# A change to a kernel

A Trainium2 kernel in raw Bass. Each change is traced through the code before it is run; then its result is given, and at the end why.

## The inputs

From the reference program:

~~~python
kernel_name = 'mk_decoder_preln_d1_seqx_r4_97a3f2'
~~~

The reference program's inputs, by name, type and shape:

~~~text
x: float32 [32, 112, 256]
ctx_1024: float32 [32, 375, 256]
L0_attn_wq: float32 [256, 8, 128]
L0_attn_wk: float32 [256, 8, 128]
L0_attn_wv: float32 [256, 8, 128]
L0_attn_wo: float32 [8, 128, 256]
L0_ffn_w1: float32 [1024, 256]
L0_ffn_b1: float32 [1024]
L0_ffn_w2: float32 [256, 1024]
L0_ffn_b2: float32 [256]
~~~

## The kernel

This version passes the check below.

~~~python
from contextlib import ExitStack
from typing import Any, NamedTuple
import numpy as np
import concourse.bass as bass
from concourse import mybir
F32 = mybir.dt.float32
F16 = mybir.dt.float16
F32R = mybir.dt.float32r
BF16 = mybir.dt.bfloat16
I16 = mybir.dt.int16
ACT = mybir.ActivationFunctionType
ALU = mybir.AluOpType
AX_X = mybir.AxisListType.X
P = 128
BANK = 512
SLOTS = 4
UNROLL = 4
LN_EPS, RMS_EPS = 1e-5, 1e-6
QK_SCALE = 1.0 / 128.0
QK_LIFT = 32.0
GELU_C0 = float(np.sqrt(2.0 / np.pi))
GELU_C1 = GELU_C0 * 0.044715
ACT_FRAC, W_FRAC = 16.0, 64.0
Q_MIN, Q_MAX = -128.0, 127.0
ROTARY_BASE = 2500
class Batch(NamedTuple):
    base: Any
    off: int
    def plus(self, d):
        return Batch(self.base, self.off + d)
    def inside(self, total):
        return not isinstance(self.base, int) or 0 <= self.base + self.off < total
    def has(self, d):
        return not isinstance(self.base, int) or self.base + self.off - d >= 0
FIRST, SECOND, THIRD = Batch(0, -1), Batch(0, 0), Batch(0, 1)
def done(j):
    return j.base + j.off + 1
def half(j, n):
    return (j.base + j.off) * 2 + n + 1
def landed(j):
    return j.base * (16 // SLOTS) + 16 * (j.off // SLOTS) + 16
def decoder_layer(nc, x, ctx_rows, wq, wk, wv, wo, w1, b1, w2, b2, tables, out):
    B, T, M = x.shape
    S = ctx_rows.shape[1]
    _, H, D = wq.shape
    HD = H * D
    F = w1.shape[0]
    MC = M // P
    FC = F // P
    SC = 3
    SP = S // SC
    HH = H // 2
    HALF = D // 2
    VW = D + 1
    OH = BANK // VW
    assert S == SC * SP and D == P and HH * T <= BANK and SP <= P and B % UNROLL == 0 and UNROLL % SLOTS == 0
    with ExitStack() as stack:
        def sb(name, shape, dt=F32):
            return stack.enter_context(nc.sbuf_tensor(name, shape, dt))
        def sem(name):
            return stack.enter_context(nc.semaphore(name))
        ident = sb("ident", [P, P])
        ident_b = sb("ident_b", [P, P], BF16)
        cos_t = sb("cos_t", [T, D])
        sin_t = sb("sin_t", [T, D])
        nhalf = sb("nhalf", [T, H])
        ln_eps = sb("ln_eps", [T, 1])
        rms_eps = sb("rms_eps", [T, H])
        w_raw = sb("w_raw", [P, MC, 3, HD])
        wqkv_hi = sb("wqkv_hi", [P, MC, 3, HD], F32R)
        wqkv_lo = sb("wqkv_lo", [P, MC, 3, HD], F32R)
        place = w_raw[:, :, :, :].rearrange("p c w n -> p (c w n)")
        wo_raw = place[:, 0:H * M].rearrange("p (h m) -> p h m", h=H)
        w1_raw = place[:, 2 * HD:4 * HD].rearrange("p (c m) -> p c m", c=FC)
        w2_raw = place[:, 4 * HD:6 * HD].rearrange("p (c f) -> p c f", c=MC)
        w1_q = place[:, 2 * HD:3 * HD].bitcast(BF16).rearrange("p (c m) -> p c m", c=FC)
        w2_q = place[:, 4 * HD:5 * HD].bitcast(BF16).rearrange("p (c f) -> p c f", c=MC)
        p_sb = place[0:T, 3 * HD:3 * HD + H * T]
        on = place[0:T, 5 * HD:6 * HD]
        wo_hi = sb("wo_hi", [P, H, M], F32R)
        wo_lo = sb("wo_lo", [P, H, M], F32R)
        w1T = sb("w1T", [P, MC, FC, P], BF16)
        w2T = sb("w2T", [P, FC, M], BF16)
        b1_raw = sb("b1_raw", [P, FC])
        b1_int = sb("b1_int", [P, FC], I16)
        b1_clip = sb("b1_clip", [P, FC])
        b1_col = sb("b1_col", [P, FC])
        b2_raw = sb("b2_raw", [T, M])
        b2_int = sb("b2_int", [T, M], I16)
        b2_clip = sb("b2_clip", [T, M])
        b2_rows = sb("b2_rows", [T, M])
        x_in = sb("x_in", [T, SLOTS, M])
        ctx_in = sb("ctx_in", [SP, 2, SC, M])
        ctx_hi = sb("ctx_hi", [SP, SC, M], F32R)
        ctx_lo = sb("ctx_lo", [SP, SC, M], F32R)
        stat = [sb(f"stat{n}", [T, 6]) for n in range(3)]
        mv = [sb(f"mv{n}", [T, 2]) for n in range(3)]
        ve = [sb(f"ve{n}", [T, 1]) for n in range(3)]
        rstd = [sb(f"rstd{n}", [T, 1]) for n in range(3)]
        wait_cell = sb("wait_cell", [1, 3])
        pool_cell = sb("pool_cell", [1, 1])
        xn1 = sb("xn1", [T, M])
        xnT_hi = sb("xnT_hi", [P, MC, T], F32R)
        xnT_lo = sb("xnT_lo", [P, MC, T], F32R)
        sq = sb("sq", [T, 2, HD])
        turn_c = sb("turn_c", [T, 2, HD])
        turn_s = sb("turn_s", [T, 2, HD])
        ss = sb("ss", [T, 2, H])
        ms = sb("ms", [T, 2, H])
        rms = sb("rms", [T, 2, H])
        qkn = sb("qkn", [T, 2, HD])
        qkT_hi = sb("qkT_hi", [P, 2, H * T], F16)
        qkT_lo = sb("qkT_lo", [P, 2, H * T], F16)
        v_sb = sb("v_sb", [T, H, VW])
        rden = sb("rden", [T, H])
        oT_hi = sb("oT_hi", [P, H, T], F32R)
        oT_lo = sb("oT_lo", [P, H, T], F32R)
        x2 = sb("x2", [T, 2, M])
        xn2 = sb("xn2", [T, M])
        xn2T = sb("xn2T", [P, MC, T])
        ctxT = sb("ctxT", [P, MC, S])
        h_sq = sb("h_sq", [SP, SC * T])
        h_t = sb("h_t", [SP, SC * T])
        g = sb("g", [SP, SC * T])
        g_hi = sb("g_hi", [SP, SC, T], F32R)
        g_lo = sb("g_lo", [SP, SC, T], F32R)
        x3 = sb("x3", [T, M])
        x3b = sb("x3b", [T, M])
        xq_int = sb("xq_int", [T, M], I16)
        xq = sb("xq", [T, M], BF16)
        xqT = sb("xqT", [P, MC, T], BF16)
        f_int = sb("f_int", [P, FC * T], I16)
        f_q = sb("f_q", [P, FC, T], BF16)
        y_all = sb("y_out", [P, SLOTS, M])
        y_out = y_all[0:T]
        w1_int = sb("w1_int", [P, FC, M], I16)
        w2_int = y_all[:, :, :].rearrange("p a m -> p (a m)").bitcast(I16).rearrange("p (c f) -> p c f", c=MC)
        psum = stack.enter_context(nc.psum_tensor("psum", [P, 8, BANK], F32))
        def bank(n, width, dt=F32):
            return psum[:, n, 0:width] if dt == F32 else psum[:, n, :].bitcast(dt)[:, 0:width]
        qT_ps, kT_ps = psum[:, 0:2, 0:HH * T], psum[:, 2:4, 0:HH * T]
        q_ps, k_ps, v_ps = psum[0:T, 4:6, :], psum[0:T, 2:4, :], psum[0:T, 0:2, :]
        s_ps = psum[0:T, 0:2, 0:HH * T]
        o_ps = psum[0:T, 4:7, 0:OH * VW]
        oT_ps = psum[:, 2:4, 0:HH * T]
        y_ps = bank(6, M)[0:T]
        xn2T_ps = bank(6, MC * T)
        h_ps = bank(7, SC * T)[0:SP]
        ctx_ps = bank(7, M)[0:T]
        xqT_ps = bank(7, MC * T, BF16)
        f_ps = psum[:, 4:6, 0:FC // 2 * T]
        f2_ps = bank(7, M)[0:T]
        ctxT_ps = psum[:, 0:2, 0:S]
        xnT_ps = bank(0, MC * T)
        table_in, wo_in, w1_in, w2_in, b_in = map(sem, ("table_in", "wo_in", "w1_in", "w2_in", "b_in"))
        qkv_in = [sem(f"w{n}{c}_in") for n in "qkv" for c in range(MC)]
        x_landed = [sem(f"x_landed{s}") for s in range(SLOTS)]
        ctx_landed = [sem(f"ctx_landed{s}") for s in range(SLOTS)]
        out_stored = [sem(f"out_stored{s}") for s in range(SLOTS)]
        ident_b_done, const_done, w_hi_done, w_lo_done, wo_done = map(sem, (
            "ident_b_done", "const_done", "w_hi_done", "w_lo_done", "wo_done"))
        w_int_done, w_q_done, wT_ready, wT_copied, b_int_done, b_clip_done, b_done = map(sem, (
            "w_int_done", "w_q_done", "wT_ready", "wT_copied", "b_int_done", "b_clip_done", "b_done"))
        xnT_ready, q_ready, k_ready, v_ready, qT_ready, kT_ready, s_ready, o_ready = map(sem, (
            "xnT_ready", "q_ready", "k_ready", "v_ready", "qT_ready", "kT_ready", "s_ready", "o_ready"))
        oT_ready, y_ready, xn2T_ready, ctxT_ready, h_ready, ctxout_ready, xqT_ready, f_ready, f2_ready = map(sem, (
            "oT_ready", "y_ready", "xn2T_ready", "ctxT_ready", "h_ready", "ctxout_ready", "xqT_ready", "f_ready", "f2_ready"))
        xnT_hi_done, q_copied, q_squared, k_copied, k_squared, v_copied, qT_hi_done, kT_hi_done = map(sem, (
            "xnT_hi_done", "q_copied", "q_squared", "k_copied", "k_squared", "v_copied", "qT_hi_done", "kT_hi_done"))
        qT_lo_done, kT_lo_done = sem("qT_lo_done"), sem("kT_lo_done")
        exp_done, p_done, oT_hi_done, xn2T_copied, ctxT_copied, h_squared, tanh_done, xqT_copied, f_int_done = map(sem, (
            "exp_done", "p_done", "oT_hi_done", "xn2T_copied", "ctxT_copied", "h_squared", "tanh_done", "xqT_copied", "f_int_done"))
        stat_done = [sem(f"stat_done{n}") for n in range(3)]
        mv_done = [sem(f"mv_done{n}") for n in range(3)]
        ve_done = [sem(f"ve_done{n}") for n in range(3)]
        rstd_done = [sem(f"rstd_done{n}") for n in range(3)]
        xn1_done, xnT_lo_done, q_summed, k_summed, q_cos_done, k_cos_done, q_sin_done, k_sin_done, q_turned, k_turned = map(sem, (
            "xn1_done", "xnT_lo_done", "q_summed", "k_summed", "q_cos_done", "k_cos_done", "q_sin_done", "k_sin_done", "q_turned", "k_turned"))
        q_ms_done, k_ms_done, q_rms_done, k_rms_done, q_normed, k_normed, rden_done, on_done = map(sem, (
            "q_ms_done", "k_ms_done", "q_rms_done", "k_rms_done", "q_normed", "k_normed", "rden_done", "on_done"))
        oT_lo_done, x2_done, xn2_done, h_u_done, g_done, x3_done = map(sem, (
            "oT_lo_done", "x2_done", "xn2_done", "h_u_done", "g_done", "x3_done"))
        g_hi_done, g_lo_done, ctx_hi_done, ctx_lo_done = map(sem, (
            "g_hi_done", "g_lo_done", "ctx_hi_done", "ctx_lo_done"))
        x3b_done, xq_int_done, xq_done, f_q_done, out_done = map(sem, (
            "x3b_done", "xq_int_done", "xq_done", "f_q_done", "out_done"))
        N_TABLES = 3
        qk_summed, qk_turned = (q_summed, k_summed), (q_turned, k_turned)
        cos_done, sin_done = (q_cos_done, k_cos_done), (q_sin_done, k_sin_done)
        qk_ms_done, qk_rms_done, qk_normed = (q_ms_done, k_ms_done), (q_rms_done, k_rms_done), (q_normed, k_normed)
        qk_copied, qk_squared = (q_copied, k_copied), (q_squared, k_squared)
        def iterations(eng, body):
            end = B - UNROLL
            for i in (FIRST, SECOND, THIRD):
                body(i)
            for n in range(2, UNROLL):
                body(Batch(0, n))
            with eng.Fori(1, end // UNROLL) as turn:
                base = eng.snap(turn * UNROLL)
                for u in range(UNROLL):
                    body(Batch(base, u))
            for n in range(end, B + 3):
                body(Batch(0, n))
        block = stack.enter_context(nc.Block())
        @block.sync
        def _(sp):
            def load_x(j):
                sp.dma_start(x_in[:, j.off % SLOTS, :], x_at(j)).then_inc(x_landed[j.off % SLOTS], 16)
            def load_ctx(j):
                sp.dma_start(ctx_in[:, j.off % 2], ctx_at(j)).then_inc(ctx_landed[j.off % SLOTS], 16)
            def x_at(j):
                return x[bass.ds(j.base + j.off, 1)].rearrange("o t m -> (o t) m")
            def ctx_at(j):
                return ctx_rows[bass.ds(j.base + j.off, 1)].rearrange("o (p c) m -> (o p) c m", c=SC)
            load_x(Batch(0, 0))
            for src, dst in ((tables[0:P, 0:P], ident[:, :]), (tables[P:P + T, 0:D], cos_t[:, :]),
                             (tables[P + T:P + 2 * T, 0:D], sin_t[:, :])):
                sp.dma_start(dst, src).then_inc(table_in, 16)
            for n, w in enumerate((wq, wk, wv)):
                for c in range(MC):
                    sp.dma_start(w_raw[:, c, n, :],
                                 w[c * P:(c + 1) * P].rearrange("p h d -> p (h d)")).then_inc(qkv_in[n * MC + c], 16)
            load_x(Batch(0, 1))
            sp.dma_start(b1_raw[:, :], b1.rearrange("(p c) -> p c", c=FC)).then_inc(b_in, 16)
            sp.dma_start(b2_raw[:, :], b2.rearrange("(o f) -> o f", o=1).broadcast_to([T, M])).then_inc(b_in, 16)
            load_ctx(Batch(0, 0))
            sp.wait_ge(w_lo_done, 3 * MC)
            sp.dma_start(w1_raw, w1.rearrange("(p c) m -> p c m", c=FC)).then_inc(w1_in, 16)
            sp.dma_start(w2_raw, w2.rearrange("(c p) f -> p c f", p=P)).then_inc(w2_in, 16)
            sp.dma_start(wo_raw, wo.rearrange("h d m -> d h m")).then_inc(wo_in, 16)
            for n in range(1, SLOTS):
                if n > 1:
                    load_x(Batch(0, n))
                else:
                    load_ctx(Batch(0, n))
            def body(i):
                b, d = i.plus(-1), i.plus(-3)
                if d.inside(B):
                    sp.wait_ge(out_done, done(d))
                    sp.dma_start(out[bass.ds(d.base + d.off, 1)].rearrange("o t m -> (o t) m"),
                                 y_out[:, d.off % SLOTS, :]).then_inc(out_stored[d.off % SLOTS], 16)
                nxt = b.plus(2)
                if b.inside(B) and nxt.inside(B):
                    sp.wait_ge(ctxT_ready, done(b))
                    sp.wait_ge(ctx_lo_done, done(b))
                    load_ctx(nxt)
                nxt = b.plus(SLOTS)
                if b.inside(B) and nxt.inside(B):
                    sp.wait_ge(x2_done, done(b))
                    load_x(nxt)
            iterations(sp, body)
            for s in range(SLOTS):
                sp.wait_ge(out_stored[s], 16 * (B // SLOTS))
        @block.gpsimd
        def _(pool):
            pool.memset(nhalf[:, :], -0.5).then_inc(const_done, 1)
            pool.memset(ln_eps[:, :], LN_EPS).then_inc(const_done, 1)
            pool.memset(rms_eps[:, :], RMS_EPS / QK_LIFT ** 2).then_inc(const_done, 1)
            pool.memset(v_sb[:, :, D:VW], 1.0).then_inc(const_done, 1)
            pool.memset(pool_cell[:, :], 0.0).then_inc(const_done, 1)
            pool.wait_ge(const_done, 5)
            pool.wait_ge(table_in, 16 * N_TABLES)
            def carry_wait():
                pool.tensor_tensor(pool_cell[:, :], pool_cell[:, :], pool_cell[:, :], ALU.mult)
            def root(n, j):
                if n < 2:
                    pool.wait_ge(mv_done[n], done(j))
                    pool.tensor_tensor(ve[n][:, :], mv[n][:, 1:2], ln_eps[:, :], ALU.add).then_inc(ve_done[n], 1)
                pool.wait_ge(ve_done[n], done(j))
                pool.tensor_tensor(rstd[n][:, :], ve[n][:, :], nhalf[:, 0:1], ALU.pow).then_inc(rstd_done[n], 1)
            def rms_root(w, j):
                pool.wait_ge(qk_summed[w], done(j))
                pool.tensor_tensor(ms[:, w, :], ss[:, w, :], rms_eps[:, :], ALU.add).then_inc(qk_ms_done[w], 1)
                pool.wait_ge(qk_ms_done[w], done(j))
                pool.tensor_tensor(rms[:, w, :], ms[:, w, :], nhalf[:, 0:H], ALU.pow).then_inc(qk_rms_done[w], 1)
            def split_g(j):
                pool.wait_ge(g_hi_done, done(j))
                pool.tensor_tensor(g_lo[:, :, :].rearrange("s c t -> s (c t)"), g[:, :],
                                   g_hi[:, :, :].rearrange("s c t -> s (c t)").bitcast(F32),
                                   ALU.subtract).then_inc(g_lo_done, 1)
            def split_ctx(j):
                pool.wait_ge(ctx_hi_done, done(j))
                pool.tensor_tensor(ctx_lo[:, :, :], ctx_in[:, j.off % 2], ctx_hi[:, :, :].bitcast(F32),
                                   ALU.subtract).then_inc(ctx_lo_done, 1)
            def add_b2(j):
                pool.wait_ge(x3_done, done(j))
                pool.tensor_tensor(x3b[:, :], x3[:, :], b2_rows[:, :], ALU.add).then_inc(x3b_done, 1)
            def mask_later_keys(j):
                pool.wait_ge(exp_done, done(j))
                carry_wait()
                p = p_sb.rearrange("k (h t) -> k h t", h=H)
                pool.affine_select(out=p, in_=p, compare_op=ALU.is_ge, fill=0.0, base=0,
                                   pattern=[[0, H], [1, T]], channel_multiplier=-1).then_inc(p_done, 1)
            def body(i):
                a, b, c, d, n, m = i, i.plus(-1), i.plus(-2), i.plus(-3), i.plus(1), i.plus(2)
                A, B_, C, D_, N, M_ = (j.inside(B) for j in (a, b, c, d, n, m))
                if i is FIRST:
                    root(0, n)
                if B_:
                    mask_later_keys(b)
                if A:
                    rms_root(0, a)
                if C:
                    split_g(c)
                if C:
                    root(2, c)
                if A:
                    rms_root(1, a)
                if B_:
                    split_ctx(b)
                if C:
                    add_b2(c)
                if B_:
                    root(1, b)
                if M_:
                    root(0, m)
            iterations(pool, body)
        @block.vector
        def _(dve):
            def fixed(out_, in_):
                return dve.tensor_scalar(out_, in_, Q_MAX, Q_MIN, ALU.min, ALU.max)
            dve.wait_ge(table_in, 16 * N_TABLES)
            dve.tensor_copy(ident_b[:, :], ident[:, :]).then_inc(ident_b_done, 1)
            def layer_stats(*norms):
                for n, rows, j in norms:
                    dve.bn_stats(stat[n][:, :], rows).then_inc(stat_done[n], 1)
                for n, rows, j in norms:
                    dve.wait_ge(stat_done[n], done(j))
                    dve.memset(wait_cell[:, n:n + 1], 0.0)
                    dve.bn_aggr(mv[n][:, :], stat[n][:, :]).then_inc(mv_done[n], 1)
                    if n == 2:
                        dve.wait_ge(mv_done[n], done(j))
                        dve.tensor_scalar(ve[n][:, :], mv[n][:, 1:2], LN_EPS, 1.0 / ACT_FRAC ** 2,
                                          ALU.add, ALU.mult).then_inc(ve_done[n], 1)
            def x_rows(j):
                return 0, x_in[:, j.off % SLOTS, :], j
            def x2_rows(j):
                return 1, x2[:, j.off % 2, :], j
            def wait_x(j):
                dve.wait_ge(x_landed[j.off % SLOTS], landed(j))
            def normalise_x(j):
                dve.wait_ge(rstd_done[0], done(j))
                dve.tensor_scalar(xn1[:, :], x_in[:, j.off % SLOTS, :], mv[0][:, 0:1], rstd[0][:, 0:1],
                                  ALU.subtract, ALU.mult).then_inc(xn1_done, 1)
            def split_xnT(j):
                dve.wait_ge(xnT_hi_done, done(j))
                dve.tensor_tensor(xnT_lo[:, :, :].rearrange("p c t -> p (c t)"), xnT_ps,
                                  xnT_hi[:, :, :].rearrange("p c t -> p (c t)").bitcast(F32),
                                  ALU.subtract).then_inc(xnT_lo_done, 1)
            def split_projection(n):
                for c in range(MC):
                    dve.wait_ge(w_hi_done, n * MC + c + 1)
                    dve.tensor_tensor(wqkv_lo[:, c, n, :], w_raw[:, c, n, :], wqkv_hi[:, c, n, :].bitcast(F32),
                                      ALU.subtract).then_inc(w_lo_done, 1)
            def clip_weights(n):
                dve.wait_ge(w_int_done, n + 1)
                fixed((w1_q, w2_q)[n], (w1_int[:, :, :], w2_int)[n]).then_inc(w_q_done, 1)
            def fixed_biases():
                dve.wait_ge(b_in, 32)
                dve.tensor_scalar(b1_int[:, :], b1_raw[:, :], W_FRAC, None, ALU.mult).then_inc(b_int_done, 1)
                dve.tensor_scalar(b2_int[:, :], b2_raw[:, :], W_FRAC, None, ALU.mult).then_inc(b_int_done, 1)
                dve.wait_ge(b_int_done, 2)
                fixed(b1_clip[:, :], b1_int[:, :]).then_inc(b_clip_done, 1)
                fixed(b2_clip[:, :], b2_int[:, :]).then_inc(b_clip_done, 1)
                dve.wait_ge(b_clip_done, 2)
                dve.tensor_scalar(b1_col[:, :], b1_clip[:, :], ACT_FRAC / W_FRAC, None, ALU.mult).then_inc(b_done, 1)
                dve.tensor_scalar(b2_rows[:, :], b2_clip[:, :], 1.0 / W_FRAC, None, ALU.mult).then_inc(b_done, 1)
            def split_wo():
                dve.wait_ge(wo_done, 1)
                dve.tensor_tensor(wo_lo[:, :, :], wo_raw, wo_hi[:, :, :].bitcast(F32), ALU.subtract).then_inc(wo_done, 1)
            def normalise_x2(j):
                dve.wait_ge(rstd_done[1], done(j))
                dve.tensor_scalar(xn2[:, :], x2[:, j.off % 2, :], mv[1][:, 0:1], rstd[1][:, 0:1],
                                  ALU.subtract, ALU.mult).then_inc(xn2_done, 1)
            def sum_squares(w, j, hs=slice(0, H)):
                dve.wait_ge(qk_squared[w], done(j))
                return dve.tensor_reduce(ss[:, w, hs], heads(sq[:, w, :])[:, hs, :], AX_X, ALU.add)
            def heads(ap):
                return ap.rearrange("t (h d) -> t h d", h=H)
            def turn_cos(w, j):
                dve.wait_ge(qk_squared[w], done(j))
                dve.tensor_tensor(turn_c[:, w, :].rearrange("t (b h d) -> t b h d", b=2, d=D),
                                  (q_ps, k_ps)[w].rearrange("t b (h d) -> t b h d", d=D),
                                  cos_t[:, :].unsqueeze(1).unsqueeze(1).broadcast_to([T, 2, HH, D]),
                                  ALU.mult).then_inc(cos_done[w], 1)
            def turn_sin(w, j):
                halves = (q_ps, k_ps)[w].rearrange("t b (h two f) -> t (b h) two f", two=2, f=HALF)[:, :, ::-1, :]
                table = sin_t[:, :].rearrange("t (two f) -> t two f", two=2).unsqueeze(1).broadcast_to([T, H, 2, HALF])
                dve.tensor_tensor(turn_s[:, w, :].rearrange("t (h two f) -> t h two f", two=2, f=HALF),
                                  halves, table, ALU.mult).then_inc(sin_done[w], 1)
            def turn(w, j):
                dve.wait_ge(cos_done[w], done(j))
                dve.wait_ge(sin_done[w], done(j))
                dve.tensor_tensor(turn_c[:, w, :], turn_c[:, w, :], turn_s[:, w, :], ALU.add).then_inc(qk_turned[w], 1)
            def normalise_k(j):
                dve.wait_ge(k_turned, done(j))
                dve.wait_ge(k_rms_done, done(j))
                dve.tensor_tensor(heads(qkn[:, 1, :]), heads(turn_c[:, 1, :]),
                                  rms[:, 1, :].unsqueeze(2).broadcast_to([T, H, D]), ALU.mult).then_inc(k_normed, 1)
            def gelu_inner(j):
                dve.wait_ge(h_squared, done(j))
                dve.scalar_tensor_tensor(out=h_t[:, :], in0=h_sq[:, :], scalar=GELU_C0, in1=h_ps,
                                         op0=ALU.add, op1=ALU.mult).then_inc(h_u_done, 1)
            def gelu_outer(j):
                dve.wait_ge(tanh_done, done(j))
                dve.scalar_tensor_tensor(out=g[:, :], in0=h_t[:, :], scalar=1.0,
                                         in1=h_ps, op0=ALU.add, op1=ALU.mult).then_inc(g_done, 1)
            def invert_sums(j):
                dve.wait_ge(o_ready, done(j))
                full = H // OH
                rest = H - full * OH
                for ps, hs, nb in ((o_ps[:, 0:full, :], slice(0, full * OH), full),
                                   (o_ps[:, full:full + 1, 0:rest * VW], slice(full * OH, H), 1)):
                    dve.reciprocal(rden[:, hs].rearrange("t (b h) -> t b h", b=nb).unsqueeze(3),
                                   ps.rearrange("t b (h e) -> t b h e", e=VW)[:, :, :, D:VW]).then_inc(rden_done, 1)
            def residual_ctx(j):
                dve.wait_ge(ctxout_ready, done(j))
                dve.scalar_tensor_tensor(out=x3[:, :], in0=ctx_ps, scalar=0.5, in1=x2[:, j.off % 2, :],
                                         op0=ALU.mult, op1=ALU.add).then_inc(x3_done, 1)
                dve.wait_ge(x3_done, done(j))
                layer_stats((2, x3[:, :], j))
            def quantise_x3(j):
                dve.wait_ge(rstd_done[2], done(j))
                dve.tensor_scalar(xq_int[:, :], x3[:, :], mv[2][:, 0:1], rstd[2][:, 0:1],
                                  ALU.subtract, ALU.mult).then_inc(xq_int_done, 1)
                dve.wait_ge(xq_int_done, done(j))
                fixed(xq[:, :], xq_int[:, :]).then_inc(xq_done, 1)
            def split_qkT(w, j):
                dve.wait_ge((qT_hi_done, kT_hi_done)[w], done(j))
                dve.tensor_tensor(qkT_lo[:, w, :].rearrange("p (b n) -> p b n", b=2), (qT_ps, kT_ps)[w],
                                  qkT_hi[:, w, :].rearrange("p (b n) -> p b n", b=2),
                                  ALU.subtract).then_inc((qT_lo_done, kT_lo_done)[w], 1)
            def split_oT(n, j):
                dve.wait_ge(oT_hi_done, half(j, n))
                hs = slice(n * HH, (n + 1) * HH)
                dve.tensor_tensor(oT_lo[:, hs, :].rearrange("p h t -> p (h t)"), oT_ps[:, n, :],
                                  oT_hi[:, hs, :].rearrange("p h t -> p (h t)").bitcast(F32),
                                  ALU.subtract).then_inc(oT_lo_done, 1)
            def clip_hidden(j):
                for n in range(2):
                    dve.wait_ge(f_int_done, half(j, n))
                    dve.tensor_scalar(f_q[:, n * FC // 2:(n + 1) * FC // 2, :].rearrange("p c t -> p (c t)"),
                                      f_int[:, n * FC // 2 * T:(n + 1) * FC // 2 * T], Q_MAX, None,
                                      ALU.min).then_inc(f_q_done, 1)
            def residual_attention(j):
                dve.wait_ge(y_ready, done(j))
                dve.tensor_tensor(x2[:, j.off % 2, :], y_ps, x_in[:, j.off % SLOTS, :], ALU.add).then_inc(x2_done, 1)
            def residual_out(j):
                dve.wait_ge(f2_ready, done(j))
                dve.wait_ge(x3b_done, done(j))
                if j.has(SLOTS):
                    dve.wait_ge(out_stored[j.off % SLOTS], landed(j.plus(-SLOTS)))
                dve.scalar_tensor_tensor(out=y_out[:, j.off % SLOTS, :], in0=f2_ps, scalar=1.0 / (ACT_FRAC * W_FRAC),
                                         in1=x3b[:, :], op0=ALU.mult, op1=ALU.add).then_inc(out_done, 1)
            def body(i):
                a, b, c, d, n, m = i, i.plus(-1), i.plus(-2), i.plus(-3), i.plus(1), i.plus(2)
                A, B_, C, D_, N, M_ = (j.inside(B) for j in (a, b, c, d, n, m))
                if B_:
                    split_qkT(0, b)
                if C:
                    normalise_x2(c)
                if B_:
                    split_qkT(1, b)
                if D_:
                    residual_out(d)
                if i is FIRST:
                    wait_x(n)
                    layer_stats(x_rows(n))
                if i is THIRD:
                    fixed_biases()
                if i is FIRST:
                    normalise_x(n)
                    split_xnT(n)
                    split_projection(0)
                    split_projection(1)
                    split_projection(2)
                if A:
                    turn_cos(0, a)
                    turn_sin(0, a)
                if N and i is not FIRST:
                    normalise_x(n)
                if C:
                    gelu_inner(c)
                if A:
                    sum_squares(0, a).then_inc(q_summed, 1)
                if i is THIRD:
                    split_wo()
                if C:
                    gelu_outer(c)
                if A:
                    turn(0, a)
                    turn_cos(1, a)
                if B_:
                    invert_sums(b)
                if A:
                    turn_sin(1, a)
                if C:
                    residual_ctx(c)
                if A:
                    sum_squares(1, a, slice(0, HH))
                if B_:
                    split_oT(0, b)
                if C:
                    quantise_x3(c)
                if A:
                    sum_squares(1, a, slice(HH, H)).then_inc(k_summed, 1)
                if i is SECOND:
                    split_xnT(n)
                    clip_weights(0)
                if B_:
                    split_oT(1, b)
                if A:
                    turn(1, a)
                if N and i is not FIRST and i is not SECOND:
                    split_xnT(n)
                if A:
                    normalise_k(a)
                if C:
                    clip_hidden(c)
                if i is SECOND:
                    clip_weights(1)
                if B_:
                    residual_attention(b)
                if M_:
                    wait_x(m)
                if B_:
                    dve.wait_ge(x2_done, done(b))
                if B_ or M_:
                    layer_stats(*([x2_rows(b)] if B_ else []), *([x_rows(m)] if M_ else []))
            iterations(dve, body)
        @block.scalar
        def _(act):
            def copy(dst, src):
                return act.activation(dst, src, ACT.Copy)
            def split_projections():
                split_xnT(Batch(0, 0))
                for n in range(3):
                    for c in range(MC):
                        act.wait_ge(qkv_in[n * MC + c], 16)
                        copy(wqkv_hi[:, c, n, :], w_raw[:, c, n, :]).then_inc(w_hi_done, 1)
            def round_weights():
                for landed_, rounded, raw in ((w1_in, w1_int[:, :, :], w1_raw), (w2_in, w2_int, w2_raw)):
                    act.wait_ge(landed_, 16)
                    act.activation(rounded, raw, ACT.Copy, scale=W_FRAC).then_inc(w_int_done, 1)
            def split_wo():
                act.wait_ge(wo_in, 16)
                copy(wo_hi[:, :, :], wo_raw).then_inc(wo_done, 1)
            def copy_wT(n):
                act.wait_ge(wT_ready, n + 1)
                dst = (w1T[:, :, :, :].rearrange("p m c f -> p m (c f)"),
                       w2T[:, :, :].rearrange("p (b c) m -> p b (c m)", b=2))[n]
                copy(dst, psum[:, 6:8, :].bitcast(BF16)).then_inc(wT_copied, 1)
            def split_qkT(w, j):
                act.wait_ge((qT_ready, kT_ready)[w], done(j))
                copy(qkT_hi[:, w, :].rearrange("p (b n) -> p b n", b=2),
                     (qT_ps, kT_ps)[w]).then_inc((qT_hi_done, kT_hi_done)[w], 1)
            def square_qk(w, j):
                act.wait_ge((q_ready, k_ready)[w], done(j))
                act.activation(sq[:, w, :].rearrange("t (b n) -> t b n", b=2), (q_ps, k_ps)[w],
                               ACT.Square, scale=1.0 / (D ** 0.5 * QK_LIFT)).then_inc(qk_squared[w], 1)
            def copy_xn2T(j):
                act.wait_ge(xn2T_ready, done(j))
                copy(xn2T[:, :, :].rearrange("p c t -> p (c t)"), xn2T_ps).then_inc(xn2T_copied, 1)
            def softmax_exp(j):
                act.wait_ge(s_ready, done(j))
                act.activation(p_sb[:, :].rearrange("k (b n) -> k b n", b=2), s_ps, ACT.Exp,
                               scale=QK_SCALE / QK_LIFT ** 2).then_inc(exp_done, 1)
            def square_h(j):
                act.wait_ge(h_ready, done(j))
                act.activation(h_sq[:, :], h_ps, ACT.Square, scale=GELU_C1 ** 0.5).then_inc(h_squared, 1)
            def tanh_h(j):
                act.wait_ge(h_u_done, done(j))
                act.activation(h_t[:, :], h_t[:, :], ACT.Tanh).then_inc(tanh_done, 1)
            def split_g(j):
                act.wait_ge(g_done, done(j))
                copy(g_hi[:, :, :].rearrange("s c t -> s (c t)"), g[:, :]).then_inc(g_hi_done, 1)
            def split_ctx(j):
                act.wait_ge(ctx_landed[j.off % SLOTS], landed(j))
                if j.has(1):
                    act.wait_ge(ctxout_ready, done(j.plus(-1)))
                copy(ctx_hi[:, :, :], ctx_in[:, j.off % 2]).then_inc(ctx_hi_done, 1)
            def copy_v(n, j):
                act.wait_ge(v_ready, half(j, n))
                copy(v_sb[:, n * HH:(n + 1) * HH, 0:D],
                     v_ps[:, n, :].rearrange("t (h d) -> t h d", d=D)).then_inc(v_copied, 1)
            def split_oT(n, j):
                act.wait_ge(oT_ready, half(j, n))
                copy(oT_hi[:, n * HH:(n + 1) * HH, :].rearrange("p h t -> p (h t)"),
                     oT_ps[:, n, :]).then_inc(oT_hi_done, 1)
            def normalise_o(n, j):
                act.wait_ge(rden_done, 2 * done(j))
                for h in range(n * HH, (n + 1) * HH):
                    last = act.activation(on[:, h * D:(h + 1) * D], o_ps[:, h // OH, (h % OH) * VW:(h % OH) * VW + D],
                                          ACT.Copy, scale=rden[:, h:h + 1])
                last.then_inc(on_done, 1)
            def normalise_q(j):
                act.wait_ge(q_turned, done(j))
                act.wait_ge(q_rms_done, done(j))
                for h in range(H):
                    last = act.activation(qkn[:, 0, h * D:(h + 1) * D], turn_c[:, 0, h * D:(h + 1) * D],
                                          ACT.Copy, scale=rms[:, 0, h:h + 1])
                last.then_inc(q_normed, 1)
            def copy_xqT(j):
                act.wait_ge(xqT_ready, done(j))
                copy(xqT[:, :, :].rearrange("p c t -> p (c t)"), xqT_ps).then_inc(xqT_copied, 1)
            def hidden(j):
                for c in range(FC):
                    if c % (FC // 2) == 0:
                        act.wait_ge(f_ready, half(j, c // (FC // 2)))
                    last = act.activation(f_int[:, c * T:(c + 1) * T],
                                          f_ps[:, c // (FC // 2), (c % (FC // 2)) * T:(c % (FC // 2) + 1) * T],
                                          ACT.Relu, bias=b1_col[:, c:c + 1], scale=1.0 / W_FRAC)
                    if c % (FC // 2) == FC // 2 - 1:
                        last.then_inc(f_int_done, 1)
            def copy_ctxT(j):
                act.wait_ge(ctxT_ready, done(j))
                copy(ctxT[:, :, :], ctxT_ps).then_inc(ctxT_copied, 1)
            def split_xnT(j):
                act.wait_ge(xnT_ready, done(j))
                copy(xnT_hi[:, :, :].rearrange("p c t -> p (c t)"), xnT_ps).then_inc(xnT_hi_done, 1)
            def body(i):
                a, b, c, d, n, m = i, i.plus(-1), i.plus(-2), i.plus(-3), i.plus(1), i.plus(2)
                A, B_, C, D_, N, M_ = (j.inside(B) for j in (a, b, c, d, n, m))
                if i is FIRST:
                    split_projections()
                if B_:
                    split_qkT(0, b)
                if i is THIRD:
                    split_wo()
                if B_:
                    split_qkT(1, b)
                if i is THIRD:
                    copy_wT(0)
                if A:
                    square_qk(0, a)
                if C:
                    copy_xn2T(c)
                if B_:
                    softmax_exp(b)
                if C:
                    square_h(c)
                if C:
                    tanh_h(c)
                if i is THIRD:
                    copy_wT(1)
                if C:
                    split_g(c)
                if A:
                    square_qk(1, a)
                if B_:
                    copy_ctxT(b)
                    normalise_o(0, b)
                    normalise_o(1, b)
                if A:
                    normalise_q(a)
                if B_:
                    split_oT(0, b)
                if A:
                    copy_v(0, a)
                if B_:
                    split_oT(1, b)
                if C:
                    copy_xqT(c)
                if N and i is not FIRST:
                    split_xnT(n)
                if A:
                    copy_v(1, a)
                if B_:
                    split_ctx(b)
                if C:
                    if isinstance(c.base, int) and c.base + c.off == 0:
                        act.wait_ge(b_done, 2)
                    hidden(c)
                if i is SECOND:
                    round_weights()
            iterations(act, body)
        @block.tensor
        def _(pe):
            def split_products(dst, pairs, first=True, last=True):
                terms = [(lh, rh) for l, r in pairs for lh, rh in ((l[0], r[0]), (l[0], r[1]), (l[1], r[0]))]
                for k, (lh, rh) in enumerate(terms):
                    product = pe.matmul(dst, lh, rh, start=first and k == 0, stop=last and k == len(terms) - 1)
                return product
            def transpose_w1():
                pe.wait_ge(ident_b_done, 1)
                pe.wait_ge(w_q_done, 1)
                for m in range(MC):
                    for c in range(FC):
                        last = pe.transpose(psum[:, 6 + m, :].bitcast(BF16)[:, c * P:(c + 1) * P],
                                            w1_q[:, c, m * P:(m + 1) * P], ident_b[:, :])
                last.then_inc(wT_ready, 1)
            def transpose_w2():
                pe.wait_ge(w_q_done, 2)
                pe.wait_ge(wT_copied, 1)
                for c in range(FC):
                    for m in range(MC):
                        at = (c % (FC // 2)) * M + m * P
                        last = pe.transpose(psum[:, 6 + c // (FC // 2), :].bitcast(BF16)[:, at:at + P],
                                            w2_q[:, m, :].rearrange("o (p c) -> o c p", c=FC)[:, c, :], ident_b[:, :])
                last.then_inc(wT_ready, 1)
            def project(w, j, ps, ready, only=None):
                for group in ([only] if only is not None else range(HD // BANK),):
                    for c in range(MC):
                        if i_first(j):
                            pe.wait_ge(w_lo_done, w * MC + c + 1)
                        for left, rights in ((xnT_hi, (wqkv_hi, wqkv_lo)), (xnT_lo, (wqkv_hi,))):
                            for n in group:
                                for right in rights:
                                    last = pe.matmul(ps[:, n, :], left[:, c, :], right[:, c, w, n * BANK:(n + 1) * BANK],
                                                     start=c == 0 and left is xnT_hi and right is wqkv_hi,
                                                     stop=c == MC - 1 and left is xnT_lo)
                    last.then_inc(ready, 1)
            def transpose_qk(w, j):
                pe.wait_ge(qk_normed[w], done(j))
                for h in range(H):
                    last = pe.transpose((qT_ps, kT_ps)[w][:, h // HH, (h % HH) * T:(h % HH + 1) * T],
                                        qkn[:, w, h * D:(h + 1) * D], ident[0:T, 0:T])
                last.then_inc((qT_ready, kT_ready)[w], 1)
            def scores(j):
                pe.wait_ge(qT_lo_done, done(j))
                pe.wait_ge(kT_lo_done, done(j))
                for h in range(H):
                    at = slice(h * T, (h + 1) * T)
                    last = split_products(s_ps[:, h // HH, (h % HH) * T:(h % HH + 1) * T],
                                          [((qkT_hi[:, 1, at], qkT_lo[:, 1, at]), (qkT_hi[:, 0, at], qkT_lo[:, 0, at]))])
                last.then_inc(s_ready, 1)
            def weigh_values(j):
                pe.wait_ge(p_done, done(j))
                pe.wait_ge(v_copied, half(j, 1))
                for h in range(H):
                    at = (h % OH) * VW
                    last = pe.matmul(o_ps[:, h // OH, at:at + VW], p_sb[:, h * T:(h + 1) * T], v_sb[:, h, :],
                                     start=h % OH == 0, stop=h % OH == OH - 1 or h == H - 1, skip_group_check=True)
                last.then_inc(o_ready, 1)
            def transpose_o(j):
                for h in range(H):
                    if h % HH == 0:
                        pe.wait_ge(on_done, half(j, h // HH))
                    last = pe.transpose(oT_ps[:, h // HH, (h % HH) * T:(h % HH + 1) * T],
                                        on[:, h * D:(h + 1) * D], ident[0:T, 0:T])
                    if h % HH == HH - 1:
                        last.then_inc(oT_ready, 1)
            def project_out(heads, j):
                if i_first(j):
                    pe.wait_ge(wo_done, 2)
                for h in heads:
                    if h % HH == 0:
                        pe.wait_ge(oT_lo_done, half(j, h // HH))
                    last = split_products(y_ps, [((oT_hi[:, h, :], oT_lo[:, h, :]), (wo_hi[:, h, :], wo_lo[:, h, :]))],
                                          first=h == 0, last=h == H - 1)
                if h == H - 1:
                    last.then_inc(y_ready, 1)
            def i_first(j):
                return isinstance(j.base, int) and j.base + j.off == 0
            def transpose_rows(dst, src, ready):
                for c in range(MC):
                    last = pe.transpose(dst[:, c * T:(c + 1) * T], src[:, c * P:(c + 1) * P], ident[0:T, 0:T])
                last.then_inc(ready, 1)
            def transpose_ctx(j):
                pe.wait_ge(ctx_landed[j.off % SLOTS], landed(j))
                for m in range(MC):
                    for c in range(SC):
                        last = pe.transpose(ctxT_ps[:, m, c * SP:(c + 1) * SP],
                                            ctx_in[:, j.off % 2, c, m * P:(m + 1) * P], ident[0:SP, 0:SP])
                last.then_inc(ctxT_ready, 1)
            def ctx_hidden(j):
                pe.wait_ge(xn2T_copied, done(j))
                pe.wait_ge(ctxT_copied, done(j))
                for c in range(SC):
                    for m in range(MC):
                        last = pe.matmul(h_ps[:, c * T:(c + 1) * T], ctxT[:, m, c * SP:(c + 1) * SP], xn2T[:, m, :],
                                         start=m == 0, stop=m == MC - 1)
                last.then_inc(h_ready, 1)
            def ctx_out(j):
                pe.wait_ge(g_lo_done, done(j))
                pe.wait_ge(ctx_lo_done, done(j))
                last = split_products(ctx_ps, [((g_hi[:, c, :], g_lo[:, c, :]), (ctx_hi[:, c, :], ctx_lo[:, c, :]))
                                               for c in range(SC)])
                last.then_inc(ctxout_ready, 1)
            def transpose_xq(j):
                pe.wait_ge(xq_done, done(j))
                for m in range(MC):
                    last = pe.transpose(xqT_ps[:, m * T:(m + 1) * T], xq[:, m * P:(m + 1) * P], ident_b[0:T, 0:T])
                last.then_inc(xqT_ready, 1)
            def hidden_units(j):
                pe.wait_ge(xqT_copied, done(j))
                for c in range(FC):
                    dst = f_ps[:, c // (FC // 2), (c % (FC // 2)) * T:(c % (FC // 2) + 1) * T]
                    for m in range(MC):
                        last = pe.matmul(dst, w1T[:, m, c, :], xqT[:, m, :], start=m == 0, stop=m == MC - 1)
                    if c % (FC // 2) == FC // 2 - 1:
                        last.then_inc(f_ready, 1)
            def out_units(j):
                for c in range(FC):
                    if c % (FC // 2) == 0:
                        pe.wait_ge(f_q_done, half(j, c // (FC // 2)))
                    last = pe.matmul(f2_ps, f_q[:, c, :], w2T[:, c, :], start=c == 0, stop=c == FC - 1)
                last.then_inc(f2_ready, 1)
            def body(i):
                a, b, c, d, n, m = i, i.plus(-1), i.plus(-2), i.plus(-3), i.plus(1), i.plus(2)
                A, B_, C, D_, N, M_ = (j.inside(B) for j in (a, b, c, d, n, m))
                if i is FIRST:
                    pe.wait_ge(table_in, 16 * N_TABLES)
                if A:
                    pe.wait_ge(xnT_lo_done, done(a))
                if B_ and i is not THIRD:
                    pe.wait_ge(v_copied, half(b, 1))
                    transpose_qk(0, b)
                    transpose_qk(1, b)
                if i is THIRD:
                    pe.wait_ge(q_sin_done, done(b))
                if A:
                    if a.has(3):
                        pe.wait_ge(f_int_done, half(a.plus(-3), 1))
                    project(0, a, q_ps, q_ready)
                if i is THIRD:
                    pe.wait_ge(v_copied, half(b, 1))
                    transpose_qk(0, b)
                    transpose_w1()
                    pe.wait_ge(k_sin_done, done(b))
                    transpose_qk(1, b)
                if D_:
                    out_units(d)
                if C:
                    pe.wait_ge(xn2_done, done(c))
                    transpose_rows(xn2T_ps, xn2, xn2T_ready)
                if B_:
                    scores(b)
                if i is THIRD:
                    transpose_w2()
                if C:
                    if c.has(1):
                        pe.wait_ge(out_done, done(c.plus(-1)))
                    ctx_hidden(c)
                if A:
                    project(1, a, k_ps, k_ready)
                if B_:
                    pe.wait_ge(exp_done, done(b))
                    transpose_ctx(b)
                if B_:
                    if A:
                        pe.wait_ge(q_sin_done, done(a))
                    if i is THIRD:
                        pe.wait_ge(wT_copied, 2)
                    weigh_values(b)
                if C:
                    ctx_out(c)
                if A:
                    if B_:
                        pe.wait_ge(ctxT_copied, done(b))
                    project(2, a, v_ps, v_ready, only=0)
                if B_:
                    if A:
                        pe.wait_ge(k_sin_done, done(a))
                    transpose_o(b)
                if A:
                    project(2, a, v_ps, v_ready, only=1)
                if N:
                    pe.wait_ge(xn1_done, done(n))
                    if A:
                        pe.wait_ge(v_copied, half(a, 0))
                    transpose_rows(xnT_ps, xn1, xnT_ready)
                if B_:
                    project_out(range(0, HH // 2), b)
                if C:
                    transpose_xq(c)
                if B_:
                    project_out(range(HH // 2, HH), b)
                if C:
                    hidden_units(c)
                if B_:
                    project_out(range(HH, H), b)
            iterations(pe, body)
def tables_of(T, D):
    half = D // 2
    freqs = np.power(np.float32(ROTARY_BASE), -np.arange(half, dtype=np.float32) / np.float32(half)).astype(np.float32)
    rad = (np.arange(T, dtype=np.float32)[:, None] * freqs[None, :]).astype(np.float32)
    cos, sin = np.cos(rad), np.sin(rad)
    rows = np.zeros((P + 2 * T, P), np.float32)
    rows[0:P] = np.eye(P, dtype=np.float32)
    rows[P:P + T] = np.concatenate([cos, cos], axis=1)
    rows[P + T:] = np.concatenate([-sin, sin], axis=1)
    return rows
def kernel(x, ctx_1024, L0_attn_wq, L0_attn_wk, L0_attn_wv, L0_attn_wo, L0_ffn_w1, L0_ffn_b1, L0_ffn_w2, L0_ffn_b2):
    from concourse import bacc
    from concourse.bass_utils import run_bass_kernel_spmd
    nc = bacc.Bacc("TRN2", target_bir_lowering=False, num_devices=1)
    given = {"x": x, "ctx_rows": ctx_1024, "wq": L0_attn_wq, "wk": L0_attn_wk, "wv": L0_attn_wv, "wo": L0_attn_wo,
             "w1": L0_ffn_w1, "b1": L0_ffn_b1, "w2": L0_ffn_w2, "b2": L0_ffn_b2,
             "tables": tables_of(x.shape[1], L0_attn_wq.shape[2])}
    arrays = {f"in_{n}": np.ascontiguousarray(a) for n, a in given.items()}
    args = [nc.dram_tensor(n, a.shape, mybir.dt.from_np(a.dtype), kind="ExternalInput").ap() for n, a in arrays.items()]
    out = nc.dram_tensor("out_y", x.shape, F32, kind="ExternalOutput").ap()
    decoder_layer(nc, *args, out)
    result = run_bass_kernel_spmd(nc, [arrays], core_ids=[0])
    return result.results[0]["out_y"]
~~~

## The check

Each version is built for the chip and then run in the instruction-level simulator with its race detector on. The run must end, and the outputs must be finite and agree with the reference within bounds. A version can fail by a data race, a semaphore race, a deadlock, NaN or inf, wrong values, a read of memory that it has not written, or a refusal by the build. The simulator fills memory that was never written with NaN and refuses most reads of bytes that still belong to an earlier tile. The race detector takes semaphore waits and drains, with what follows from them, as order. Queue order serves between TensorE's matmuls and transposes, except in the row-tile case below; on another engine it does not order a compute instruction's write after an earlier compute instruction's read, whatever the distance. It also counts as data races, when nothing orders them, two engines on one PSUM bank and 32-partition quadrant, reads included; two matmuls from different row tiles of one tiling mode into one bank and quadrant; and two Pool instructions in which different Q7 cores both read or both write the same 16 partitions, the cores being counted from each operand's start partition. A wait on an engine's compute instruction covers its earlier compute instructions. Most reads of SBUF or PSUM bytes last written under another tensor's name are refused, padding included.

## Change 1, to the kernel above

~~~diff
--- before.py
+++ after.py
@@ -234,15 +234,14 @@
                 else:
                     load_ctx(Batch(0, n))
             def body(i):
-                b, d = i.plus(-1), i.plus(-3)
+                b, c, d = i.plus(-1), i.plus(-2), i.plus(-3)
                 if d.inside(B):
                     sp.wait_ge(out_done, done(d))
                     sp.dma_start(out[bass.ds(d.base + d.off, 1)].rearrange("o t m -> (o t) m"),
                                  y_out[:, d.off % SLOTS, :]).then_inc(out_stored[d.off % SLOTS], 16)
-                nxt = b.plus(2)
-                if b.inside(B) and nxt.inside(B):
-                    sp.wait_ge(ctxT_ready, done(b))
-                    sp.wait_ge(ctx_lo_done, done(b))
+                nxt = c.plus(2)
+                if c.inside(B) and nxt.inside(B):
+                    sp.wait_ge(ctx_lo_done, done(c))
                     load_ctx(nxt)
                 nxt = b.plus(SLOTS)
                 if b.inside(B) and nxt.inside(B):
@@ -296,6 +295,8 @@
                 A, B_, C, D_, N, M_ = (j.inside(B) for j in (a, b, c, d, n, m))
                 if i is FIRST:
                     root(0, n)
+                if C:
+                    split_ctx(c)
                 if B_:
                     mask_later_keys(b)
                 if A:
@@ -306,8 +307,6 @@
                     root(2, c)
                 if A:
                     rms_root(1, a)
-                if B_:
-                    split_ctx(b)
                 if C:
                     add_b2(c)
                 if B_:
@@ -477,12 +476,11 @@
                 if A:
                     turn_cos(0, a)
                     turn_sin(0, a)
+                    sum_squares(0, a).then_inc(q_summed, 1)
+                if C:
+                    gelu_inner(c)
                 if N and i is not FIRST:
                     normalise_x(n)
-                if C:
-                    gelu_inner(c)
-                if A:
-                    sum_squares(0, a).then_inc(q_summed, 1)
                 if i is THIRD:
                     split_wo()
                 if C:
@@ -515,8 +513,6 @@
                     split_xnT(n)
                 if A:
                     normalise_k(a)
-                if C:
-                    clip_hidden(c)
                 if i is SECOND:
                     clip_weights(1)
                 if B_:
@@ -527,6 +523,8 @@
                     dve.wait_ge(x2_done, done(b))
                 if B_ or M_:
                     layer_stats(*([x2_rows(b)] if B_ else []), *([x_rows(m)] if M_ else []))
+                if C:
+                    clip_hidden(c)
             iterations(dve, body)
         @block.scalar
         def _(act):
@@ -593,13 +591,15 @@
                     last = act.activation(on[:, h * D:(h + 1) * D], o_ps[:, h // OH, (h % OH) * VW:(h % OH) * VW + D],
                                           ACT.Copy, scale=rden[:, h:h + 1])
                 last.then_inc(on_done, 1)
-            def normalise_q(j):
-                act.wait_ge(q_turned, done(j))
-                act.wait_ge(q_rms_done, done(j))
-                for h in range(H):
+            def normalise_q(n, j):
+                if n == 0:
+                    act.wait_ge(q_turned, done(j))
+                    act.wait_ge(q_rms_done, done(j))
+                for h in range(n * HH, (n + 1) * HH):
                     last = act.activation(qkn[:, 0, h * D:(h + 1) * D], turn_c[:, 0, h * D:(h + 1) * D],
                                           ACT.Copy, scale=rms[:, 0, h:h + 1])
-                last.then_inc(q_normed, 1)
+                if n == 1:
+                    last.then_inc(q_normed, 1)
             def copy_xqT(j):
                 act.wait_ge(xqT_ready, done(j))
                 copy(xqT[:, :, :].rearrange("p c t -> p (c t)"), xqT_ps).then_inc(xqT_copied, 1)
@@ -629,6 +629,8 @@
                     split_wo()
                 if B_:
                     split_qkT(1, b)
+                if C:
+                    split_ctx(c)
                 if i is THIRD:
                     copy_wT(0)
                 if A:
@@ -651,22 +653,21 @@
                     copy_ctxT(b)
                     normalise_o(0, b)
                     normalise_o(1, b)
-                if A:
-                    normalise_q(a)
                 if B_:
                     split_oT(0, b)
                 if A:
                     copy_v(0, a)
                 if B_:
                     split_oT(1, b)
+                if A:
+                    normalise_q(0, a)
                 if C:
                     copy_xqT(c)
                 if N and i is not FIRST:
                     split_xnT(n)
                 if A:
                     copy_v(1, a)
-                if B_:
-                    split_ctx(b)
+                    normalise_q(1, a)
                 if C:
                     if isinstance(c.base, int) and c.base + c.off == 0:
                         act.wait_ge(b_done, 2)
~~~

### Trace

1. Hunks in order.
- sync body: `load_ctx` now fetches `c.plus(2)` (batch i). It waits only on `ctx_lo_done` of c=i-2; the `ctxT_ready` wait goes. Touches `ctx_in`, `ctx_landed`.
- gpsimd: `split_ctx(c)` goes first in the body, and `split_ctx(b)` is removed. Touches `ctx_hi`, `ctx_lo`, `ctx_in`.
- vector: `sum_squares(0,a)` sits directly after `turn_sin(0,a)`, and `normalise_x(n)` comes after `gelu_inner(c)`. Touches `ss`, `xn1`, bank 7 read.
- vector: `clip_hidden(c)` moves to the body end. Touches `f_int`, `f_q`.
- scalar: `normalise_q` is cut in two halves around `copy_xqT`, `split_xnT`, `copy_v(1,a)`; `q_normed` rises once, in the second half.
- scalar: `split_ctx(c)` follows `split_qkT(1,b)`, and `split_ctx(b)` is removed.

2. Load counts. Prologue loads ctx 0 and 1. Body i=-1,0,1: c is -3,-2,-1, no load. i=2 loads ctx 2, i=3 loads 3, loop turn 1 loads 4..7, and the tail stops at i=B-1. Each batch is loaded once. In the loop, i.off=u gives semaphore `u % 4` and slot `u % 2`. Reads of c at u=0: off=-2, slot 0, semaphore 2, `landed` = base*4 - 16 + 16 = base*4. Batch base-2 is load number base/4 on semaphore 2, which makes 4*base. The values agree.

3. Does the load of batch i overwrite ctx i-2 while TensorE still transposes it, now that `sp.wait_ge(ctxT_ready, ...)` is gone? The pool's `ctx_lo_done(c)` follows `pool.wait_ge(ctx_hi_done, done(j))`. That increment comes from scalar in body i. Scalar passed `act.wait_ge(ctxT_ready, done(j))` for the same batch in `copy_ctxT(b)` of body i-1. The transpose is therefore covered, and the scalar and pool reads are covered directly.

4. Can two loads on one `ctx_landed` mix? Load j+4 follows `ctx_lo_done(j+2)`. Scalar waited for landed(j) two bodies before that increment, and TensorE's wait for j precedes `ctxT_ready(j)`. Full counts only, one transfer in flight per semaphore; the Trainium skill asks for exactly that on DMA semaphores.

5. `ctx_hi`/`ctx_lo` reuse. Scalar waits `ctxout_ready` of c-1 before rewriting `ctx_hi`, and the pool rewrites `ctx_lo` after `ctx_hi_done`. `ctx_out(c-1)` had waited on `ctx_lo_done`, so the pool's earlier read is covered too. `ctx_out(c)` in body i waits `ctx_lo_done, done(j)`. First trip i=2: `j.has(1)` is false for batch 0 and ctx 0 has landed. Last trip i=B+1 handles B-1.

6. Does the earlier placement make a cycle? Scalar's `split_ctx(c)` needs `ctxout_ready(c-1)`, whose inputs (`g_lo`, `ctx_lo`) belong to body i-1, and TensorE issues it in body i-1. The pool's `split_ctx(c)` needs only that scalar copy, which precedes `softmax_exp(b)`, so `mask_later_keys(b)` still gets its `exp_done`. Sync in body i waits `out_done(d)`, `ctx_lo_done(c)`, `x2_done(b)`, all reachable in body i. The x for DVE's `wait_x(m)`, batch i+2, was loaded by sync body i-1. ctx i is wanted by TensorE only in body i+1. No cycle.

7. Scalar's late wait on `ctxout_ready(c)` left body i. Who leaned on it? `g_hi` is rewritten in body i+1 after `g_done(c+1)`, and vector had waited `ctxout_ready` in `residual_ctx(c)`; besides, scalar's own `split_ctx` in body i+1 waits it first. The pool's late `ctx_hi_done` wait also left. Its later writes wait on vector increments: `rstd[1]` on `mv_done[1](b)` after `normalise_x2(c)`, `rstd[0]` on `mv_done[0](m)` after `normalise_x(n)`, `x3b` on `x3_done(c)` after `residual_out(d)`. `pool_cell` between two `carry_wait` calls: `exp_done(b+1)` follows `scores(b+1)`, after `weigh_values(b)`, which waited `p_done(b)`. All pool operands start at partition 0, so the core split is unchanged.

8. `sum_squares(0,a)` earlier: `dve.wait_ge(qk_squared[w], done(j))` was already met in `turn_cos`. `ss[:,0]` of a-1 was read by the pool before `k_rms_done(a-1)`, waited in `normalise_k`. `sq[:,0]` is rewritten by scalar in body i+1 after its wait on `q_turned(a)`, and `turn(0,a)` comes later than the sum. Closed.

9. `normalise_x(n)` after `gelu_inner(c)`: could `h_squared(c)` depend on `xn1(n)`? `ctx_hidden(c)` needs `xn2T_copied`, `ctxT_copied(c)` and `out_done(c-1)`; none uses n. TensorE asks `xn1_done(n)` only after `project(2, a, ..., only=1)`. The old `xn1` was read by the transpose that `split_xnT` in body i-1 depended on. The `mv[0]` read precedes `bn_aggr(m)` with the `xnT_hi_done(n)` wait between them.

10. `clip_hidden(c)` last. `f_q` rewrite: `f2_ready(d)` was waited in `residual_out(d)`, so `out_units(d)` is over. `f_int` rewrite in body i+1: scalar waits `f_ready(c+1)`, issued after `out_units` of batch c waited both `f_q_done` halves. Bank 4/5 reads of `hidden` are guarded by `pe.wait_ge(f_int_done, half(a.plus(-3), 1))`; in the tail, where A is false, by the `f_q_done` waits before `weigh_values`. Bank 7: `f2_ps` is written after `f_q_done`, hence after `copy_xqT`.

11. Did `residual_attention` or `layer_stats` lean on the `f_int_done` wait? The x2 slot's last reader, `residual_ctx(c-1)`, was followed by `dve.wait_ge(x3_done, ...)`. `mv[1]` read in `normalise_x2(c)` reaches `y_ready(b)` through `xn2_done`, which TensorE waits. Neither needed it. y is produced after `hidden_units` on TensorE without any need of `f_q`, so no hang follows.

12. `normalise_q` halves. Half 0 waits `q_turned` and `q_rms_done`; half 1 follows on the same queue, and its increment covers half 0. `turn_c[:,0]` is rewritten after `q_squared(a+1)`, a later scalar instruction than both halves. `rms[:,0]` follows `q_summed(a+1)`, behind the same increment. The `qkn` rewrite follows scalar's `qT_ready(b)` wait. `turn_s[:,0]` is ordered by the same path through the `q_turned` wait.

13. Scalar order for hangs: `split_oT(0,b)` needs `transpose_o`, which needs `on_done` and `k_sin_done(a)`; neither needs `q_normed(a)`, first used in body i+1. At i=0, vector's `clip_weights(0)` waits for `round_weights` after both halves; `turn(0,0)` and the pool's `rms_root(0,0)` come before it. At i=1, C is false, so the `copy_wT` order is unchanged.

14. No new tensor, shape, dtype or operand appears; nothing new for the build to refuse. Arithmetic is the same per batch.

15. Weighing: no fault found. The riskiest access is the DMA into `ctx_in` without its own `ctxT_ready` wait, closed by scalar's `act.wait_ge(ctxT_ready, done(j))` in `copy_ctxT` ahead of `ctx_hi_done`. The forecast is a pass.

Verdict before the run: it passes the check (chance of passing: 92 in 100).

### Result

The version passed the check.

## Why change 1 passed

A near version deadlocked:

~~~text
DeadlockException: Deadlock detected!
simulate(): machine quiescent with 35 timeline(s) still parked — deadlock:
  core 0 I-1667: parked on SemWait { wait: SyncWait { sync_type: semaphore, id: 148, ant_name: Some("ctxout_ready"), wait_mode: sem_ge_imm, wait_value: Some(1), wait_reg: None }, receive_overhead_ns: 8 }
  core 0 I-273: parked on SemWait { wait: SyncWait { sync_type: semaphore, id: 209, ant_name: Some("ctx_hi_done"), wait_mode: sem_ge_imm, wait_value: Some(2), wait_reg: None }, receive_overhead_ns: 35 }
[cut]
~~~

From that version to this one:

~~~diff
--- before.py
+++ after.py
@@ -235,13 +235,12 @@
                     load_ctx(Batch(0, n))
             def body(i):
-                b, d = i.plus(-1), i.plus(-3)
+                b, c, d = i.plus(-1), i.plus(-2), i.plus(-3)
                 if d.inside(B):
                     sp.wait_ge(out_done, done(d))
                     sp.dma_start(out[bass.ds(d.base + d.off, 1)].rearrange("o t m -> (o t) m"),
                                  y_out[:, d.off % SLOTS, :]).then_inc(out_stored[d.off % SLOTS], 16)
-                nxt = b.plus(2)
-                if b.inside(B) and nxt.inside(B):
-                    sp.wait_ge(ctxT_ready, done(b))
-                    sp.wait_ge(ctx_lo_done, done(b))
+                nxt = c.plus(2)
+                if c.inside(B) and nxt.inside(B):
+                    sp.wait_ge(ctx_lo_done, done(c))
                     load_ctx(nxt)
                 nxt = b.plus(SLOTS)
@@ -297,6 +296,7 @@
                 if i is FIRST:
                     root(0, n)
-                if B_:
-                    split_ctx(b)
+                if C:
+                    split_ctx(c)
+                if B_:
                     mask_later_keys(b)
                 if A:
@@ -630,5 +630,6 @@
                 if B_:
                     split_qkT(1, b)
-                    split_ctx(b)
+                if C:
+                    split_ctx(c)
                 if i is THIRD:
                     copy_wT(0)
~~~

The change could most easily have broken at the place of `split_ctx` in the scalar queue. It now stands before `square_h`, `tanh_h` and `split_g(c)`, and it waits `act.wait_ge(ctxout_ready, done(j.plus(-1)))`.

With `split_ctx(c)` that wait names batch i-3. Its `ctx_out` belongs to body i-1, and every input of it was issued there, so the wait can be met.

The near version called `split_ctx(b)` at that place, which waits for `ctx_out` of c in the same body. TensorE's `ctx_out(c)` waits `g_lo_done`. That needs the pool's `split_g(c)`, hence `g_hi_done`, hence scalar's own `split_g(c)`, queued behind the wait.

At i=2 the batch is 1, so the wait is `ctxout_ready` at 1. The pool's `split_ctx(b)` stands before `mask_later_keys(b)` and waits `ctx_hi_done` at 2. Both values are in the message. The message names no engine, but the first wait is likely scalar's: vector's own wait in `residual_ctx(0)` lies behind `h_squared`, which scalar had not reached.

The pool's move must match. The pool left at b with scalar at c would also likely stall (not run), since `p_done(b)` would wait on a scalar copy of body i+1.

The deciding rule, that a queue held at a wait issues nothing behind it, is read from the code and fits the message.

On a chip. No chip run of this version is shown, and a pass in the simulator leaves that open.

The trace in hindsight. The forecast was right. Step 6 decided it: `ctxout_ready(c-1)` has its inputs in body i-1, and the scalar copy precedes `softmax_exp(b)`, so the pool still reaches `mask_later_keys(b)`. Step 13 covers the remaining scalar waits. Step 15 named another access as riskiest; the near version's run shows that the batch given to `split_ctx` was a closer danger, which step 6 had already closed. The result settles the hang doubts in steps 6, 9, 11 and 13 and the ordering doubts in steps 3, 5, 7, 8, 10 and 12 for this simulator only.

To carry over. When a copy with a wait on another engine's result moves earlier in a pipelined body, check which batch it waits for and whether that result needs an instruction now queued behind the wait. Move the consumer on the other queue to the same batch.
